# Re-timing the attention output turn and normalisation: new places in the three-bank PSUM ring, later value matmuls, and normalise and low-part steps moved inside the maxima reductions

A Trainium2 kernel in raw Bass, reviewed for correctness before it was run.

## The reference

~~~python
import numpy as np
import jax
import jax.numpy as jnp
def _softmax(x, axis=-1):
    return jax.nn.softmax(x, axis=axis)
def _gelu(x):
    return jax.nn.gelu(x, approximate=True)
def _silu(x):
    return jax.nn.silu(x)
def _sigmoid(x):
    return jax.nn.sigmoid(x)
def _layernorm(x, axis=-1, eps=1e-05):
    m = jnp.mean(x, axis=axis, keepdims=True)
    v = jnp.var(x, axis=axis, keepdims=True)
    return (x - m) / jnp.sqrt(v + eps)
def _scatter_add(tgt, idx, src, axis=0):
    return tgt.at[idx].add(src)
def _segment_sum(src, seg, n):
    return jax.ops.segment_sum(src, seg, n)
kernel_name = 'mk_seq_postln_d1_jaxref_r8_f6368e'
def setup_inputs(seed: int=0):
    np.random.seed(seed)
    _w = jnp.asarray
    def _L0_attn_setup():
        import jax, jax.numpy as jnp
        import numpy as np
        N_HEAD = 16
        N_EMBD = 128
        key = jax.random.key(seed)
        k1, k2 = jax.random.split(key)
        x = jax.random.normal(k1, (2, 256, N_EMBD), dtype=jnp.float32)
        w_qkv = jax.random.normal(k2, (N_EMBD, 3 * N_EMBD), dtype=jnp.float32) * N_EMBD ** (-0.5)
        return {'x': x, 'w_qkv': w_qkv}
    _L0_attn_in = _L0_attn_setup()
    def _L0_ffn_setup():
        import jax, jax.numpy as jnp
        import numpy as np
        DIM = 128
        HIDDEN = 384
        SCALE = 1.0 / 127.0
        def _dequant(w_int, dtype):
            return w_int.astype(dtype) * jnp.asarray(SCALE, dtype)
        key = jax.random.key(seed)
        k_x, k_g, k_u, k_d = jax.random.split(key, 4)
        x = jax.random.normal(k_x, (4, 256, DIM), dtype=jnp.float32)
        w_gate = jax.random.randint(k_g, (HIDDEN, DIM), -127, 128, dtype=jnp.int32)
        w_up = jax.random.randint(k_u, (HIDDEN, DIM), -127, 128, dtype=jnp.int32)
        w_down = jax.random.randint(k_d, (DIM, HIDDEN), -127, 128, dtype=jnp.int32)
        return {'x': x, 'w_gate': w_gate, 'w_up': w_up, 'w_down': w_down}
    _L0_ffn_in = _L0_ffn_setup()
    _d = {'L0_attn_x': _L0_attn_in['x'], 'L0_attn_w_qkv': _L0_attn_in['w_qkv'], 'L0_ffn_w_gate': _L0_ffn_in['w_gate'], 'L0_ffn_w_up': _L0_ffn_in['w_up'], 'L0_ffn_w_down': _L0_ffn_in['w_down']}
    _x0 = _d['L0_attn_x']
    _d['L0_attn_x'] = jax.random.normal(jax.random.fold_in(jax.random.key(seed), 1), (8, 512, 128), dtype=_x0.dtype)
    del _x0
    return _d
def reference(L0_attn_x, L0_attn_w_qkv, L0_ffn_w_gate, L0_ffn_w_up, L0_ffn_w_down):
    def _L0_attn_ref(x, w_qkv):
        import jax, jax.numpy as jnp
        import numpy as np
        N_HEAD = 16
        N_EMBD = 128
        B, T, C = x.shape
        H = N_HEAD
        D = C // H
        qkv = x @ w_qkv
        q, k, v = jnp.split(qkv, 3, axis=2)
        q = q.reshape(B, T, H, D).transpose(0, 2, 1, 3)
        k = k.reshape(B, T, H, D).transpose(0, 2, 1, 3)
        v = v.reshape(B, T, H, D).transpose(0, 2, 1, 3)
        att = jnp.einsum('bhtd,bhsd->bhts', q, k) / np.sqrt(D).astype(np.float32)
        causal = jnp.tril(jnp.ones((T, T), dtype=bool))
        att = jnp.where(causal, att, -jnp.inf)
        att = jax.nn.softmax(att, axis=-1)
        out = jnp.einsum('bhts,bhsd->bhtd', att, v)
        return out.transpose(0, 2, 1, 3).reshape(B, T, C)
    def _L0_ffn_ref(x, w_gate, w_up, w_down):
        import jax, jax.numpy as jnp
        import numpy as np
        DIM = 128
        HIDDEN = 384
        SCALE = 1.0 / 127.0
        def _dequant(w_int, dtype):
            return w_int.astype(dtype) * jnp.asarray(SCALE, dtype)
        wg = _dequant(w_gate, x.dtype)
        wu = _dequant(w_up, x.dtype)
        wd = _dequant(w_down, x.dtype)
        gate = jnp.einsum('bsd,hd->bsh', x, wg)
        up = jnp.einsum('bsd,hd->bsh', x, wu)
        h = jax.nn.silu(gate) * up
        return jnp.einsum('bsh,dh->bsd', h, wd)
    x = L0_attn_x
    x = _layernorm(x + _L0_attn_ref(x, L0_attn_w_qkv), axis=-1)
    x = _layernorm(x + _L0_ffn_ref(x, L0_ffn_w_gate, L0_ffn_w_up, L0_ffn_w_down), axis=-1)
    return x
_drawn_inputs = setup_inputs
def setup_inputs(seed=0):
    import zlib
    import numpy as np
    out = dict(_drawn_inputs(seed))
    spreads = {}
    factors = {}
    for name, (base, spread) in spreads.items():
        noise = np.random.default_rng([zlib.crc32(name.encode()), seed]).standard_normal(out[name].shape)
        drawn = base * np.exp(spread * noise) if base else spread * noise
        out[name] = jnp.asarray(drawn.astype(out[name].dtype))
    for name, factor in factors.items():
        out[name] = (out[name] * factor).astype(out[name].dtype)
    return out
~~~

## The kernel before

This version passed the check below.

~~~python
from contextlib import ExitStack
import concourse.bass as bass
from concourse import mybir
F32 = mybir.dt.float32
F32R = mybir.dt.float32r
BF16 = mybir.dt.bfloat16
I32 = mybir.dt.int32
ALU = mybir.AluOpType
ACT = mybir.ActivationFunctionType
AX = mybir.AxisListType
P = 128
B, T, C = 8, 512, 128
H, D = 16, 8
HID = 384
NB = T // P
HG = 4
NG = H // HG
GROUPS = B * NG
SLOTS = 5
UNITS = 2 * SLOTS
TERMS = 4
KD = TERMS * D
KM = KD + 1
KS = KD + 3
MX = 10
LAG = 2
VW = 32
MASKED = -3.0e38
SM_SCALE = 1.0 / float(D) ** 0.5
W_SCALE = 1.0 / 127.0
EPS = 1e-5
HC = HID // P
SCR = 16 * 4
LOADED = 16 * 4
NM_LOADED = 16 * 2
def key_block_place(hh, j):
    return ((hh, 0), (HG + hh, 0), (2 * HG + hh % 2, 256 * (hh // 2)), (HG + hh, 384))[j]
def max_blocks(k):
    if k < HG:
        return [(k, 3, 0)]
    if k < 2 * HG:
        return [(k - HG, 2, 0), (k - HG, 0, 384)]
    return [(k - 2 * HG, 1, 0), (k - 2 * HG + 2, 1, 256)]
MX_PLACE = (0, 1, 2, 3, 5, 6, 7, 8, 9, 10)
NM_PLACE = 4
OT_PLACE = 11
def attention_ffn(nc, x, w_qkv, w_gate, w_up, w_down, out):
    ctx = ExitStack()
    with ctx:
        def sb(name, shape, dt):
            return ctx.enter_context(nc.sbuf_tensor(name, shape, dt))
        def sem(name):
            return ctx.enter_context(nc.semaphore(name))
        psum = ctx.enter_context(nc.psum_tensor("psum", [P, 8, 512], F32))
        st_ps = [psum[:, 0:2, :], psum[:, 2:4, :]]
        mx_ps = [psum[:, 4, :], psum[:, 5, :], psum[:, 6, :]]
        pv_ps = psum[:, 7, :]
        identf = sb("identf", [P, P], F32)
        tri_f = sb("tri_f", [P, 4, P], F32)
        tri = sb("tri", [P, 4, P], BF16)
        wqkv = sb("wqkv", [P, 3 * C], F32)
        wraw = sb("wraw", [P, 3, HID], I32)
        wdeq = sb("wdeq", [P, 3, HID], F32)
        wT = sb("wT", [P, 3, HID], F32)
        xa = [sb(f"xa{u}", [P, NB, C], F32) for u in range(2)]
        xT = sb("xT", [P, T], F32)
        res = sb("res", [P, B * NB, C], F32)
        parts = sb("parts", [P, 2, 2, T], F32)
        qx = [sb(f"qx{u}", [P, 2 * NG, T], F32) for u in range(2)]
        kx = [sb(f"kx{u}", [P, 2 * NG, T], F32) for u in range(2)]
        vx = [sb(f"vx{u}", [P, NB * H * VW + VW // 2], F32) for u in range(2)]
        nm = [sb(f"nm{u}", [P, HG, 8], F32) for u in range(2)]
        nm_parts = sb("nm_parts", [P, P], F32)
        nm_T = [sb(f"nm_T{u}", [2 * HG * NB, P], F32) for u in range(2)]
        pt = [sb(f"pt{u}", [P, UNITS, 512], F32) for u in range(2)]
        oT = sb("oT", [P, T], F32)
        rsum = sb("rsum", [P, 2 * NB * HG], F32)
        attn = sb("attn", [P, NB, C], F32)
        scr_q = [nc.dram_tensor(f"scr_q{u}", (H * D, TERMS, T), F32, kind="Internal").ap() for u in range(2)]
        scr_k = [nc.dram_tensor(f"scr_k{u}", (H * D, TERMS, T), F32, kind="Internal").ap() for u in range(2)]
        stats = sb("stats", [P, 2, NB, 6], F32)
        mv = sb("mv", [P, 2, NB, 2], F32)
        veps = sb("veps", [P, 2, NB], F32)
        rstd = sb("rstd", [P, 2, NB], F32)
        minus_half = sb("minus_half", [P, NB], F32)
        x1 = [sb(f"x1_{u}", [P, NB, C], F32) for u in range(2)]
        x1T = [sb(f"x1T{u}", [P, T], F32) for u in range(2)]
        sg = [sb(f"sg{u}", [P, T], F32) for u in range(2)]
        hid = sb("hid", [P, HC, T], F32)
        r2 = sb("r2", [P, NB, C], F32)
        yo = [sb(f"yo{u}", [P, NB, C], F32) for u in range(2)]
        x_in = [sem(f"x_in{u}") for u in range(2)]
        res_in = sem("res_in")
        w_in = sem("w_in")
        wff_in = sem("wff_in")
        ident_made = sem("ident_made")
        tri_step = sem("tri_step")
        tri_made = sem("tri_made")
        rows_set = sem("rows_set")
        v_zeroed = sem("v_zeroed")
        v_ones = sem("v_ones")
        small_set = sem("small_set")
        pool_gate = sem("pool_gate")
        dve_gate = sem("dve_gate")
        xt_made = sem("xt_made")
        xt_copied = sem("xt_copied")
        q_made = sem("q_made")
        k_made = sem("k_made")
        v_made = sem("v_made")
        v_copied = sem("v_copied")
        hi_made = sem("hi_made")
        lo_made = sem("lo_made")
        scr_written = sem("scr_written")
        qk_loaded = [[sem(f"qk_loaded{u}{g}") for g in range(NG)] for u in range(2)]
        mx_full = sem("mx_full")
        mx_reduced = sem("mx_reduced")
        nm_made = sem("nm_made")
        nm_hi = sem("nm_hi")
        nm_split = sem("nm_split")
        nm_turned = sem("nm_turned")
        nm_copied = sem("nm_copied")
        nm_loaded = sem("nm_loaded")
        st_full = sem("st_full")
        exp_done = sem("exp_done")
        diag_done = sem("diag_done")
        pv_done = sem("pv_done")
        ot_copied = sem("ot_copied")
        o_turned = sem("o_turned")
        rs_made = sem("rs_made")
        attn_made = sem("attn_made")
        res_made = sem("res_made")
        out_stored = [sem(f"out_stored{u}") for u in range(2)]
        wff_deq = sem("wff_deq")
        wff_turned = sem("wff_turned")
        wff_copied = sem("wff_copied")
        st1_made = sem("st1_made")
        mv1_made = sem("mv1_made")
        ve1_made = sem("ve1_made")
        rstd1_made = sem("rstd1_made")
        x1_made = sem("x1_made")
        x1_turned = sem("x1_turned")
        x1t_copied = sem("x1t_copied")
        gate_full = sem("gate_full")
        up_full = sem("up_full")
        silu_done = sem("silu_done")
        hid_made = sem("hid_made")
        y_full = sem("y_full")
        r2_made = sem("r2_made")
        st2_made = sem("st2_made")
        mv2_made = sem("mv2_made")
        ve2_made = sem("ve2_made")
        rstd2_made = sem("rstd2_made")
        yo_made = sem("yo_made")
        x_v = x.rearrange("b (n p) c -> b p n c", p=P)
        out_v = out.rearrange("b (n p) c -> b p n c", p=P)
        def bodies(eng, body):
            with eng.Fori(0, (B - 2) // 2) as i:
                for u in range(2):
                    body(i, u, True, True)
            body((B - 2) // 2, 0, False, True)
            body((B - 2) // 2, 1, False, False)
        def fills(i, u, n):
            return i + (u + n // NG) // 2 + 1, (u + n // NG) % 2
        def whole_batches(eng, step):
            step(0, 0, True, False)
            with eng.Fori(0, (B - 4) // 2) as i:
                step(2 * i + 1, 1, False, False)
                step(2 * i + 2, 0, False, False)
            step(B - 3, 1, False, False)
            step(B - 2, 0, False, False)
            step(B - 1, 1, False, True)
        block = ctx.enter_context(nc.Block())
        @block.sync
        def _(sp):
            def x_of(b):
                return x_v[bass.ds(b, 1)].rearrange("a p n c -> (a p) n c")
            def write_parts(b, u):
                for n, scr in enumerate((scr_q[u], scr_k[u])):
                    for part, made in enumerate((hi_made, lo_made)):
                        sp.wait_ge(made, 2 * b + n + 1)
                        terms = (scr[:, 2 * part:2 * part + 2, :], scr[:, part::2, :])[n]
                        sp.dma_start(terms, parts[:, n, part, :].unsqueeze(1).to_broadcast([P, 2, T])).then_inc(scr_written, 16)
            def read_rows(b, u, g):
                half, par = g // 2, g % 2
                sp.wait_ge(scr_written, SCR * b + SCR)
                for dst, scr in ((qx[u], scr_q[u]), (kx[u], scr_k[u])):
                    src = scr.rearrange("(a e y d) r t -> a y (d r) e t", a=2, e=2, y=4, d=D)
                    for f in range(2):
                        sp.dma_start(dst[64 * f:64 * f + KD, 2 * g:2 * g + 2, :],
                                     src[half, 2 * f + par]).then_inc(qk_loaded[u][g], 16)
            def load_negmax(m, u, g):
                sp.wait_ge(nm_copied, m + 1)
                for f in range(2):
                    sp.dma_start(qx[u][64 * f + KM:64 * f + KS, 2 * g:2 * g + 2, :]
                                 .rearrange("r e (i q) -> r (e i) q", q=P),
                                 nm_T[g % 2][16 * f:16 * f + 16, :]).then_inc(nm_loaded, 16)
            for u in range(2):
                sp.sem_inc(out_stored[u], 16)
            sp.dma_start(xa[0][:], x_of(0)).then_inc(x_in[0], 16)
            sp.dma_start(wqkv[:], w_qkv).then_inc(w_in, 16)
            sp.dma_start(xa[1][:], x_of(1)).then_inc(x_in[1], 16)
            for n, w in enumerate((w_gate, w_up)):
                sp.dma_start(wraw[:, n, :].rearrange("p (c d) -> p c d", c=HC),
                             w.rearrange("(c p) d -> p c d", p=P)).then_inc(wff_in, 16)
            sp.dma_start(wraw[:, 2, :], w_down).then_inc(wff_in, 16)
            write_parts(0, 0)
            sp.wait_ge(rows_set, 2)
            for g in range(NG):
                read_rows(0, 0, g)
            write_parts(1, 1)
            sp.wait_ge(rows_set, 4)
            load_negmax(0, 0, 0)
            for g in range(2):
                read_rows(1, 1, g)
            load_negmax(1, 0, 1)
            def body(i, u, prep, more):
                b = 2 * i + u
                for n in range(NG):
                    if more or n + 2 < NG:
                        load_negmax(NG * b + n + 2, fills(i, u, n + 2)[1], (n + 2) % NG)
                    if n == 0:
                        if prep:
                            sp.wait_ge(xt_made, b + 1)
                            sp.dma_start(xa[u][:], x_of(b + 2)).then_inc(x_in[u], 16)
                        sp.dma_start(res[:, bass.ds(NB * b, NB), :], x_of(b)).then_inc(res_in, 16)
                        if more:
                            for g in (2, 3):
                                sp.wait_ge(st_full, SLOTS * NG * b)
                                read_rows(b + 1, 1 - u, g)
                    if n == 2 and prep:
                        for g in range(NG):
                            sp.wait_ge(qk_loaded[u][g], LOADED * fills(i, u, 0)[0])
                        write_parts(b + 2, u)
                    if n == 3 and prep:
                        sp.wait_ge(st_full, SLOTS * NG * b + SLOTS * 2)
                        for g in range(2):
                            read_rows(b + 2, u, g)
            bodies(sp, body)
            with sp.Fori(0, B // 2) as i:
                for u in range(2):
                    sp.wait_ge(yo_made, NB * 2 * i + NB * (u + 1))
                    sp.dma_start(out_v[bass.ds(2 * i + u, 1)].rearrange("a p n c -> (a p) n c"),
                                 yo[u][:]).then_inc(out_stored[u], 16)
            for u in range(2):
                sp.wait_ge(out_stored[u], 16 + 16 * (B // 2))
        @block.tensor
        def _(pe):
            turn = [0]
            def next_pair():
                turn[0] += 1
                return st_ps[(turn[0] - 1) % 2]
            def transposes4(dst, src):
                for n in range(NB):
                    last = pe.transpose(dst[:, P * n:P * n + P], src[:, P * n:P * n + P], identf[:])
                return last
            def turn_x(b, i, u, dst):
                pe.wait_ge(x_in[u], 16 * i + 16)
                transposes4(dst, xa[u][:].rearrange("p n c -> p (n c)")).then_inc(xt_made, 1)
            def project_qk(b, pair):
                pe.wait_ge(xt_copied, b + 1)
                for n in range(2):
                    pe.matmul(pair[:, n, :], wqkv[:, C * n:C * n + C], xT[:],
                              start=True, stop=True).then_inc((q_made, k_made)[n], 1)
            def project_v(b, dst):
                pe.wait_ge(xt_copied, b + 1)
                for n in range(NB):
                    last = pe.matmul(dst[:, C * n:C * n + C], xT[:, P * n:P * n + P], wqkv[:, 2 * C:3 * C],
                                     start=True, stop=True)
                last.then_inc(v_made, 1)
            def turn_negmax(m):
                pe.wait_ge(nm_split, m + 1)
                pe.transpose(mx_ps[NM_PLACE % 3][:, 0:P], nm_parts[:], identf[:]).then_inc(nm_turned, 1)
            def turn_out(hf):
                pe.wait_ge(ot_copied, hf + 2)
                transposes4(mx_ps[OT_PLACE % 3], oT[:]).then_inc(o_turned, 1)
            def scores(u, g, s):
                pair = next_pair()
                for bank in (2 * s, 2 * s + 1):
                    blocks = [(hh, j) for hh in range(HG) for j in range(NB) if key_block_place(hh, j)[0] == bank]
                    for n, (hh, j) in enumerate(blocks):
                        col, width, at = key_block_place(hh, j)[1], T - P * j, 64 * (hh % 2)
                        last = pe.matmul(pair[:, bank % 2, col:col + width],
                                         kx[u][at:at + KS, 2 * g + hh // 2, P * j:P * j + P].bitcast(F32R),
                                         qx[u][at:at + KS, 2 * g + hh // 2, P * j:T].bitcast(F32R),
                                         start=(n == 0), stop=(n == len(blocks) - 1), skip_group_check=True)
                last.then_inc(st_full, 1)
            def maxima(u, g, k):
                bank, at = mx_ps[MX_PLACE[k] % 3], 64 * (k % 2)
                blocks = max_blocks(k)
                for n, (hh, i, col) in enumerate(blocks):
                    width = P * (i + 1)
                    pe.matmul(bank[:, col:col + width],
                              qx[u][at:at + KM, 2 * g + hh // 2, P * i:P * i + P].bitcast(F32R),
                              kx[u][at:at + KM, 2 * g + hh // 2, 0:width].bitcast(F32R),
                              start=(n == 0), stop=False, skip_group_check=True)
                diag = [(col + P * i) // P for _, i, col in blocks]
                diagonal = bank.rearrange("p (m c) -> p m c", c=P)[:, diag[0]:NB:max(1, diag[-1] - diag[0]), :]
                for part in range(2):
                    dst = diagonal[:, :, 64 * part:64 * part + 64]
                    mask = tri[at:at + 64, 2 + part, 0:64 * len(diag)].rearrange("p (m c) -> p m c", c=64)
                    last = pe.matmul(dst, tri[at:at + 64, part, :], mask, start=False, stop=(part == 1),
                                     skip_group_check=True)
                last.then_inc(mx_full, 1)
            def values(G, u, g, j):
                half, par = g // 2, g % 2
                pe.wait_ge(diag_done, NB * G + (1, 2, 4, 3)[j])
                for hh in range(HG):
                    bank, col = key_block_place(hh, j)
                    at = (j * H + 8 * half + 2 * hh + par) * VW + (VW // 2) * (1 - par)
                    last = pe.matmul(pv_ps[VW * hh:VW * hh + VW, P * j:T], vx[u][:, at:at + VW],
                                     pt[g % 2][:, bank, col:col + T - P * j], start=(j == 0 and par == 0),
                                     stop=(j == NB - 1 and par == 1), skip_group_check=True)
                if j == NB - 1:
                    last.then_inc(pv_done, 1)
            def group(G, S=None, M=None, NM=None, PV=None, before=None, X=None, OT=None, after_ot=None):
                for s in range(SLOTS):
                    if S is not None:
                        u, g, freed = S
                        if s == 0:
                            pe.wait_ge(nm_loaded, NM_LOADED * G + NM_LOADED)
                            for sem_, value in freed:
                                pe.wait_ge(sem_, value)
                        elif s == SLOTS - 1 and X is not None:
                            pe.wait_ge(exp_done, SLOTS * G + SLOTS - 1)
                        elif not (isinstance(G, int) and G == 0 and s == 1):
                            pe.wait_ge(exp_done, SLOTS * G + s - 1)
                        else:
                            pe.wait_ge(wff_copied, 3)
                        scores(u, g, s)
                    if M is not None:
                        m, um, gm, filled = M
                        if s == 0:
                            pe.wait_ge(qk_loaded[um][gm], LOADED * filled)
                        for k in (2 * s, 2 * s + 1):
                            if not (isinstance(m, int) and m == 0 and k < 3):
                                if k < 2:
                                    pe.wait_ge(mx_reduced, MX * m - 1 + k)
                                elif k == 2 and before is not None:
                                    pe.wait_ge(*before)
                                elif k == 6 and NM is not None:
                                    pe.wait_ge(nm_copied, NM + 1)
                                elif k > 2:
                                    pe.wait_ge(mx_reduced, MX * m + (1, 3, 4, 4, 5, 6, 7)[k - 3])
                            maxima(um, gm, k)
                    if s == 1 and NM is not None:
                        pe.wait_ge(mx_reduced, MX * M[0] + 2 if M is not None else MX * GROUPS)
                        turn_negmax(NM)
                    if PV is not None and s < 3:
                        b, u, n = PV
                        if s == 0:
                            pe.wait_ge(exp_done, SLOTS * (G - 1) + SLOTS)
                            if n == 0:
                                pe.wait_ge(v_copied, b + 1)
                            if n % 2 == 0:
                                pe.wait_ge(ot_copied, 2 * b + n // 2 + 1)
                        for j in ((0,), (1,), (2, 3))[s]:
                            values(G - 1, u, n, j)
                    if s == 3 and X is not None:
                        pe.wait_ge(exp_done, SLOTS * G + 3)
                        X(next_pair())
                    if s == SLOTS - 1 and OT is not None:
                        pe.wait_ge(mx_reduced, MX * M[0] + 8 if M is not None else MX * GROUPS)
                        if M is None and OT == 2 * B - 1:
                            pe.wait_ge(attn_made, 2 * B)
                        turn_out(OT)
            pe.wait_ge(ident_made, 1)
            pair = next_pair()
            turn_x(0, 0, 0, pair[:, 0, :])
            pe.wait_ge(w_in, 16)
            project_qk(0, next_pair())
            pair = next_pair()
            project_v(0, pair[:, 0, :])
            turn_x(1, 0, 1, pair[:, 1, :])
            pe.wait_ge(lo_made, 2)
            project_qk(1, next_pair())
            pe.wait_ge(wff_deq, 3)
            pe.wait_ge(v_copied, 1)
            pe.wait_ge(xt_copied, 2)
            pair = next_pair()
            for n in range(3):
                if n == 2:
                    pe.wait_ge(lo_made, 4)
                    pair = next_pair()
                for c in range(HC):
                    last = pe.transpose(pair[:, n % 2, P * c:P * c + P], wdeq[:, n, P * c:P * c + P], identf[:])
                last.then_inc(wff_turned, 1)
            pe.wait_ge(rows_set, 2)
            pe.wait_ge(tri_made, 4)
            group(-2, M=(0, 0, 0, 1))
            group(-1, M=(1, 0, 1, 1), NM=0)
            group(0, S=(0, 0, [(wff_copied, 2)]), M=(2, 0, 2, 1), NM=1)
            pe.wait_ge(rows_set, 4)
            def body(i, u, prep, more):
                b = 2 * i + u
                def take_v_x(pair):
                    project_v(b + 1, pair[:, 0, :])
                    if prep:
                        turn_x(b + 2, i + 1, u, pair[:, 1, :])
                for n in range(NG):
                    G = NG * b + n + 1
                    S = M = X = None
                    if more or n + 1 < NG:
                        freed = [(exp_done, SLOTS * G - 1)]
                        if n == 1 and more:
                            freed = [(v_copied, b + 2)] + ([(xt_copied, b + 3)] if prep else [])
                        if n == 2 and prep:
                            freed = [(lo_made, 2 * b + 6)]
                        S = (fills(i, u, n + 1)[1], (n + 1) % NG, freed)
                    if more or n + 1 + LAG < NG:
                        filled, um = fills(i, u, n + 1 + LAG)
                        M = (G + LAG, um, (n + 1 + LAG) % NG, filled)
                    if n == 0 and more:
                        X = take_v_x
                    if n == 1 and prep:
                        def X(pair):
                            project_qk(b + 2, pair)
                    group(G, S, M, G + 1 if more or n + 2 < NG else None, (b, u, n),
                          (attn_made, 2 * b + 1 + n // 2) if n % 2 == 0 else None, X,
                          2 * b + n // 2 if n % 2 else None)
            bodies(pe, body)
            def turn_x1(c, u):
                pe.wait_ge(x1_made, NB * c + NB)
                if not (isinstance(c, int) and c == 0):
                    pe.wait_ge(x1t_copied, c)
                transposes4(psum[:, 0, :], x1[u][:].rearrange("p n c -> p (n c)")).then_inc(x1_turned, 1)
            def ffn(c, u, first, last_one):
                pe.wait_ge(x1t_copied, c + 1)
                for m in range(HC):
                    k = HC * u + m
                    if not (first and m < 2):
                        pe.wait_ge(silu_done, HC * c + m - 1)
                        pe.wait_ge(hid_made, HC * c + m - 1)
                    pe.matmul(psum[:, 1 + k % 2, :], wT[:, 0, P * m:P * m + P], x1T[u][:],
                              start=True, stop=True).then_inc(gate_full, 1)
                    pe.matmul(psum[:, 3 + k % 2, :], wT[:, 1, P * m:P * m + P], x1T[u][:],
                              start=True, stop=True).then_inc(up_full, 1)
                if not last_one:
                    turn_x1(c + 1, 1 - u)
                if not first:
                    pe.wait_ge(r2_made, c)
                for m in range(HC):
                    pe.wait_ge(hid_made, HC * c + m + 1)
                    for n in range(NB):
                        last = pe.matmul(psum[:, 5, C * n:C * n + C], hid[:, m, P * n:P * n + P],
                                         wT[:, 2, P * m:P * m + P], start=(m == 0 and n == 0),
                                         stop=(m == HC - 1 and n == NB - 1), skip_group_check=True)
                last.then_inc(y_full, 1)
            turn_x1(0, 0)
            whole_batches(pe, ffn)
        @block.scalar
        def _(act):
            copy = ACT.Copy
            turn = [0]
            def next_pair():
                turn[0] += 1
                return st_ps[(turn[0] - 1) % 2]
            def copy_xt(b, src):
                act.wait_ge(xt_made, b + 1)
                if not (isinstance(b, int) and b == 0):
                    act.wait_ge(k_made, b)
                    act.wait_ge(v_made, b)
                act.activation(xT[:], src, copy).then_inc(xt_copied, 1)
            def first_parts(b, pair):
                for n in range(2):
                    act.wait_ge((q_made, k_made)[n], b + 1)
                    if n == 0 and not (isinstance(b, int) and b == 0):
                        act.wait_ge(scr_written, SCR * b)
                    act.activation(parts[:, n, 0, :].bitcast(F32R), pair[:, n, :], copy).then_inc(hi_made, 1)
            def copy_v(b, u, src):
                act.wait_ge(v_made, b + 1)
                if not (isinstance(b, int) and b < 2):
                    act.wait_ge(pv_done, NG * b - NG)
                v_at = vx[u][:, 0:NB * H * VW].rearrange("p (n h w) -> p n h w", n=NB, h=H)
                act.activation(v_at[:, :, :, VW // 2:VW // 2 + D], src.rearrange("p (n h d) -> p n h d", n=NB, h=H),
                               copy).then_inc(v_copied, 1)
            def exp_slot(G, g, s):
                act.wait_ge(st_full, SLOTS * G + s + 1)
                if s == 0 and not (isinstance(G, int) and G < 2):
                    act.wait_ge(pv_done, G - 1)
                act.activation(pt[g % 2][:, 2 * s:2 * s + 2, :], next_pair(), ACT.Exp,
                               scale=SM_SCALE).then_inc(exp_done, 1)
            def copy_negmax(m, g):
                act.wait_ge(nm_turned, m + 1)
                if not (isinstance(m, int) and m < 2):
                    act.wait_ge(nm_loaded, NM_LOADED * (m - 1))
                act.activation(nm_T[g % 2][:], mx_ps[NM_PLACE % 3][0:2 * HG * NB, 0:P], copy).then_inc(nm_copied, 1)
            def copy_out(hf):
                act.wait_ge(pv_done, 2 * hf + 2)
                if not (isinstance(hf, int) and hf == 0):
                    act.wait_ge(o_turned, hf + 1)
                act.activation(oT[:], pv_ps, copy).then_inc(ot_copied, 1)
            act.sem_inc(ot_copied, 1)
            act.sem_inc(o_turned, 1)
            copy_xt(0, next_pair()[:, 0, :])
            first_parts(0, next_pair())
            pair = next_pair()
            act.wait_ge(v_ones, 2)
            copy_v(0, 0, pair[:, 0, :])
            copy_xt(1, pair[:, 1, :])
            first_parts(1, next_pair())
            pair = next_pair()
            for n in range(3):
                if n == 2:
                    pair = next_pair()
                act.wait_ge(wff_turned, n + 1)
                act.activation(wT[:, n, :], pair[:, n % 2, 0:HID], copy).then_inc(wff_copied, 1)
            copy_negmax(0, 0)
            for s in range(SLOTS):
                exp_slot(0, 0, s)
                if s == 1:
                    copy_negmax(1, 1)
            def body(i, u, prep, more):
                b = 2 * i + u
                for n in range(NG):
                    G = NG * b + n + 1
                    for s in range(SLOTS):
                        if more or n + 1 < NG:
                            exp_slot(G, (n + 1) % NG, s)
                        if s == 1 and (more or n + 2 < NG):
                            copy_negmax(G + 1, n)
                        if s == 3:
                            if n == 0 and more:
                                pair = next_pair()
                                copy_v(b + 1, 1 - u, pair[:, 0, :])
                                if prep:
                                    copy_xt(b + 2, pair[:, 1, :])
                            if n == 1 and prep:
                                first_parts(b + 2, next_pair())
                            if n % 2 == 1:
                                copy_out(2 * b + n // 2)
            bodies(act, body)
            def copy_x1t(c, u):
                act.wait_ge(x1_turned, c + 1)
                if not (isinstance(c, int) and c < 2):
                    act.wait_ge(up_full, HC * c - HC)
                act.activation(x1T[u][:], psum[:, 0, :], copy).then_inc(x1t_copied, 1)
            def ffn(c, u, first, last_one):
                for m in range(HC):
                    k = HC * u + m
                    act.wait_ge(gate_full, HC * c + m + 1)
                    if not (first and m < 2):
                        act.wait_ge(hid_made, HC * c + m - 1)
                    act.activation(sg[k % 2][:], psum[:, 1 + k % 2, :], ACT.Silu).then_inc(silu_done, 1)
                if not last_one:
                    copy_x1t(c + 1, 1 - u)
            copy_x1t(0, 0)
            whole_batches(act, ffn)
        @block.vector
        def _(dve):
            turn = [0]
            def low_parts(b, pair):
                for n in range(2):
                    dve.wait_ge(hi_made, 2 * b + n + 1)
                    dve.tensor_tensor(parts[:, n, 1, :].bitcast(F32R), pair[:, n, :], parts[:, n, 0, :],
                                      ALU.subtract).then_inc(lo_made, 1)
            def reduce_group(M, g):
                best = nm[g % 2]
                for k in range(MX):
                    if k == 0 and not (isinstance(M, int) and M < 2):
                        dve.wait_ge(nm_split, M - 1)
                    dve.wait_ge(mx_full, MX * M + k + 1)
                    bank = mx_ps[MX_PLACE[k] % 3]
                    if k < HG:
                        dst, src = best[:, k, 6:7], bank
                    elif k < 2 * HG:
                        dst, src = best[:, k - HG, 0:4], bank.rearrange("p (j c) -> p j c", j=4)
                    else:
                        dst = best[:, k - 2 * HG::2, 4]
                        src = bank.rearrange("p (e c) -> p e c", e=2)
                    dve.tensor_reduce(dst, src, AX.X, ALU.max, negate=True).then_inc(mx_reduced, 1)
                dve.wait_ge(mx_reduced, MX * M + 2 * HG)
                dve.tensor_reduce(best[:, :, 5], best[:, :, 0:3], AX.X, ALU.min).then_inc(nm_made, 1)
            def normalise(hf, half, b):
                dve.wait_ge(o_turned, hf + 2)
                turned = mx_ps[OT_PLACE % 3]
                dve.reciprocal(rsum[:], turned.rearrange("p (r w) -> p r w", w=VW // 2)[:, :, D]).then_inc(rs_made, 1)
                if half == 0:
                    dve.wait_ge(res_made, b + 1)
                dve.wait_ge(rs_made, hf + 1)
                dve.tensor_tensor(attn[:, :, 64 * half:64 * half + 64].rearrange("p n (r d) -> p n r d", d=D),
                                  turned.rearrange("p (n r w) -> p n r w", n=NB, w=VW // 2)[:, :, :, 0:D],
                                  rsum[:].rearrange("p (n r) -> p n r", n=NB).unsqueeze(3)
                                  .to_broadcast([P, NB, 2 * HG, D]), ALU.mult).then_inc(attn_made, 1)
            dve.sem_inc(attn_made, 1)
            dve.memset(qx[0][:], 0.0).then_inc(rows_set, 1)
            low_parts(0, st_ps[1])
            low_parts(1, st_ps[1])
            for M in range(LAG + 1):
                reduce_group(M, M)
            turn[0] = 6 + SLOTS
            def body(i, u, prep, more):
                b = 2 * i + u
                for n in range(NG):
                    G = NG * b + n + 1
                    last = not more and n + 1 == NG
                    if more or n + 1 + LAG < NG:
                        reduce_group(G + LAG, (n + 1 + LAG) % NG)
                    if not last:
                        turn[0] += SLOTS
                    if n == 0 and more:
                        turn[0] += 1
                    if n == 1 and prep:
                        low_parts(b + 2, st_ps[(turn[0] - 1) % 2])
                        turn[0] += 1
                    if n % 2 == 1 and not last:
                        normalise(2 * b + n // 2, n // 2, b)
            bodies(dve, body)
            def norm_stats(src, k, st_made, mv_made, count):
                for n in range(NB):
                    dve.bn_stats(stats[:, k, n, :], src(n)).then_inc(st_made, 1)
                dve.wait_ge(st_made, count)
                dve.sem_inc(dve_gate, 1)
                for n in range(NB):
                    dve.bn_aggr(mv[:, k, n, :], stats[:, k, n, :]).then_inc(mv_made, 1)
            def stats1(c):
                dve.wait_ge(res_made, c + 2)
                if not (isinstance(c, int) and c == 0):
                    dve.wait_ge(ve1_made, c)
                    dve.wait_ge(x1_made, NB * c)
                norm_stats(lambda n: res[:, bass.ds(NB * c + n, 1), :].rearrange("p a c -> p (a c)"), 0, st1_made,
                           mv1_made, NB * c + NB)
            def norm1(c, u):
                dve.wait_ge(rstd1_made, c + 1)
                if not (isinstance(c, int) and c < 2):
                    dve.wait_ge(x1_turned, c - 1)
                    dve.wait_ge(r2_made, c - 1)
                for n in range(NB):
                    dve.tensor_scalar(x1[u][:, n, :], res[:, bass.ds(NB * c + n, 1), :].rearrange("p a c -> p (a c)"),
                                      mv[:, 0, n, 0:1], rstd[:, 0, n:n + 1], ALU.subtract, ALU.mult).then_inc(x1_made, 1)
            def ffn(c, u, first, last_one):
                for m in range(HC):
                    k = HC * u + m
                    dve.wait_ge(silu_done, HC * c + m + 1)
                    dve.wait_ge(up_full, HC * c + m + 1)
                    if not first and m == 0:
                        dve.wait_ge(y_full, c)
                    dve.tensor_tensor(hid[:, m, :], psum[:, 3 + k % 2, :], sg[k % 2][:], ALU.mult).then_inc(hid_made, 1)
                    if m == 0 and not last_one:
                        norm1(c + 1, 1 - u)
                if not (last_one or isinstance(c, int) and c == B - 2):
                    stats1(c + 2)
                dve.wait_ge(y_full, c + 1)
                if not first:
                    dve.wait_ge(yo_made, NB * c)
                dve.tensor_tensor(r2[:].rearrange("p n c -> p (n c)"), psum[:, 5, :],
                                  x1[u][:].rearrange("p n c -> p (n c)"), ALU.add).then_inc(r2_made, 1)
                dve.wait_ge(r2_made, c + 1)
                norm_stats(lambda n: r2[:, n, :], 1, st2_made, mv2_made, NB * c + NB)
            stats1(0)
            norm1(0, 0)
            stats1(1)
            normalise(2 * B - 1, 1, B - 1)
            whole_batches(dve, ffn)
        @block.gpsimd
        def _(pool):
            pool.sem_inc(res_made, 1)
            pool.memset(identf[:], 0.0).then_inc(small_set, 1)
            pool.wait_ge(small_set, 1)
            pool.affine_select(out=identf[:], in_=identf[:], pattern=[[-1, P]], compare_op=ALU.not_equal, fill=1.0,
                               base=0, channel_multiplier=1).then_inc(ident_made, 1)
            pool.memset(tri_f[:], 0.0).then_inc(small_set, 1)
            pool.wait_ge(ident_made, 1)
            pool.memset(kx[0][:], 1.0).then_inc(rows_set, 1)
            pool.wait_ge(small_set, 2)
            pool.wait_ge(rows_set, 2)
            n = 0
            for f in range(2):
                half = tri_f[64 * f:64 * f + 64]
                for part in range(2):
                    pool.affine_select(out=half[:, part, :], in_=half[:, part, :], pattern=[[-1, P]],
                                       compare_op=ALU.not_equal, fill=1.0, base=64 * part,
                                       channel_multiplier=1).then_inc(tri_step, 1)
                    for m in range(2):
                        keys = half[:, 2 + part, 64 * m:64 * m + 64]
                        pool.affine_select(out=keys, in_=keys, pattern=[[-1, 64]], compare_op=ALU.is_ge, fill=MASKED,
                                           base=0, channel_multiplier=1).then_inc(tri_step, 1)
                n += 6
                pool.wait_ge(tri_step, n)
                pool.affine_select(out=half[:, 3, :], in_=half[:, 3, :], pattern=[[0, P]], compare_op=ALU.not_equal,
                                   fill=MASKED, base=-63, channel_multiplier=1).then_inc(tri_step, 1)
                row = half[:, 1, 0:64]
                pool.affine_select(out=row, in_=row, pattern=[[0, 64]], compare_op=ALU.not_equal,
                                   fill=1.0, base=-63, channel_multiplier=1).then_inc(tri_step, 1)
                last = half[:, 1, 64:P]
                pool.affine_select(out=last, in_=last, pattern=[[1, 64]], compare_op=ALU.not_equal,
                                   fill=0.0, base=-126, channel_multiplier=1).then_inc(tri_step, 1)
                n += 3
            pool.wait_ge(tri_step, n)
            for part in range(4):
                pool.tensor_scalar(tri[:, part, :], tri_f[:, part, :], 1.0, 0.0, ALU.mult, ALU.add).then_inc(tri_made, 1)
            pool.memset(minus_half[:], -0.5).then_inc(small_set, 1)
            pool.memset(nm_parts[:], 0.0).then_inc(small_set, 1)
            for u in range(2):
                pool.memset(vx[u][:], 0.0).then_inc(v_zeroed, 1)
                pool.wait_ge(v_zeroed, u + 1)
                pool.memset(vx[u][:, 0:NB * H * VW].rearrange("p (s w) -> p s w", w=VW)[:, :, VW // 2 + D:VW // 2 + D + 1],
                            1.0).then_inc(v_ones, 1)
            pool.wait_ge(wff_in, 48)
            for n in range(3):
                pool.tensor_scalar(wdeq[:, n, :], wraw[:, n, :], W_SCALE, 0.0, ALU.mult, ALU.add).then_inc(wff_deq, 1)
            pool.wait_ge(wff_deq, 3)
            pool.memset(qx[1][:], 0.0).then_inc(rows_set, 1)
            pool.memset(kx[1][:], 1.0).then_inc(rows_set, 1)
            pool.wait_ge(rows_set, 4)
            pool.wait_ge(small_set, 4)
            def split_negmax(M, g):
                def rows(part):
                    return nm_parts[:, 0:32].rearrange("p (f r e i) -> p e f r i", f=2, r=2, e=2)[:, :, :, part, :]
                best = nm[g % 2][:, :, 3:7].rearrange("p (e f) i -> p e f i", e=2)
                pool.wait_ge(nm_made, M + 1)
                pool.wait_ge(mx_reduced, MX * M + MX)
                if not (isinstance(M, int) and M == 0):
                    pool.wait_ge(nm_turned, M)
                pool.sem_inc(pool_gate, 1)
                pool.tensor_scalar(rows(0).bitcast(F32R), best, 1.0, 0.0, ALU.mult, ALU.add).then_inc(nm_hi, 1)
                pool.wait_ge(nm_hi, M + 1)
                pool.tensor_tensor(rows(1), best, rows(0), ALU.subtract).then_inc(nm_split, 1)
            def clear_diagonal(G, g, s):
                for j in {1: (0,), 3: (1, 3), 4: (2,)}[s]:
                    bank, col = key_block_place(0, j)
                    step = 256 if j == 2 else 512
                    blocks = (pt[g % 2][:].rearrange("p b q -> p (b q)")[:, 512 * bank:512 * bank + HG * step]
                              .rearrange("p (h q) -> p h q", h=HG)[:, :, col:col + P])
                    pool.wait_ge(exp_done, SLOTS * G + s + 1)
                    pool.sem_inc(pool_gate, 1)
                    pool.affine_select(out=blocks, in_=blocks, pattern=[[0, HG], [1, P]], compare_op=ALU.is_ge,
                                       fill=0.0, base=0, channel_multiplier=-1).then_inc(diag_done, 1)
            def add_attention(b):
                pool.wait_ge(res_in, 16 * b + 16)
                pool.wait_ge(attn_made, 2 * b + 3)
                x_b = res[:, bass.ds(NB * b, NB), :]
                pool.tensor_tensor(x_b, x_b, attn[:], ALU.add).then_inc(res_made, 1)
            split_negmax(0, 0)
            split_negmax(1, 1)
            for s in (1, 3, 4):
                clear_diagonal(0, 0, s)
            split_negmax(2, 0)
            def body(i, u, prep, more):
                b = 2 * i + u
                for n in range(NG):
                    G = NG * b + n + 1
                    if more or n + 1 < NG:
                        for s in (1, 3, 4):
                            clear_diagonal(G, (n + 1) % NG, s)
                    if more or n + 1 + LAG < NG:
                        split_negmax(G + LAG, (n + 1 + LAG) % NG)
                if more:
                    add_attention(b)
            bodies(pool, body)
            def inverse_deviation(c, k, mv_made, ve_made, rstd_made):
                pool.wait_ge(mv_made, NB * c + NB)
                pool.sem_inc(pool_gate, 1)
                pool.tensor_scalar(veps[:, k, :], mv[:, k, :, 1], 1.0, EPS, ALU.mult, ALU.add).then_inc(ve_made, 1)
                pool.wait_ge(ve_made, c + 1)
                pool.tensor_tensor(rstd[:, k, :], veps[:, k, :], minus_half[:], ALU.pow).then_inc(rstd_made, 1)
            def norm2(c, u):
                pool.wait_ge(rstd2_made, c + 1)
                if not (isinstance(c, int) and c < 2):
                    pool.wait_ge(out_stored[u], 8 * (c - u) + 16)
                pool.sem_inc(pool_gate, 1)
                for n in range(NB):
                    pool.tensor_scalar(yo[u][:, n, :], r2[:, n, :], mv[:, 1, n, 0:1], rstd[:, 1, n:n + 1],
                                       ALU.subtract, ALU.mult).then_inc(yo_made, 1)
            def ffn(c, u, first, last_one):
                if not (last_one or isinstance(c, int) and c == B - 2):
                    inverse_deviation(c + 2, 0, mv1_made, ve1_made, rstd1_made)
                inverse_deviation(c, 1, mv2_made, ve2_made, rstd2_made)
                norm2(c, u)
            inverse_deviation(0, 0, mv1_made, ve1_made, rstd1_made)
            inverse_deviation(1, 0, mv1_made, ve1_made, rstd1_made)
            add_attention(B - 1)
            whole_batches(pool, ffn)
_INS = ["L0_attn_x", "L0_attn_w_qkv", "L0_ffn_w_gate", "L0_ffn_w_up", "L0_ffn_w_down"]
def kernel(**inputs):
    import numpy as np
    import concourse.bacc as bacc
    from concourse.bass_utils import run_bass_kernel_spmd
    nc = bacc.Bacc("TRN2", target_bir_lowering=False, num_devices=1)
    arrays, args = {}, []
    for name in _INS:
        a = np.ascontiguousarray(inputs[name])
        arrays[name] = a
        args.append(nc.dram_tensor(name, a.shape, mybir.dt.from_np(a.dtype), kind="ExternalInput").ap())
    out = nc.dram_tensor("out", (B, T, C), F32, kind="ExternalOutput").ap()
    attention_ffn(nc, *args, out)
    return run_bass_kernel_spmd(nc, [arrays], core_ids=[0]).results[0]["out"]
~~~

## The change

The change takes the output transpose off the tail of each odd group and gives it place 5 in the rotating PSUM ring, in the middle of the following even group. The vector engine then normalises between two maxima reductions. Value matmuls move to slots 1, 2 and 4, `copy_out` runs after the last exp of a group, and the low parts of the next projection are taken after the eighth reduction. A dummy first half, made from an `oT` filled with ones, keeps every loop trip identical and replaces the hand-set starting counts.

~~~diff
--- before.py
+++ after.py
@@ -40,11 +40,11 @@
         return [(k, 3, 0)]
     if k < 2 * HG:
         return [(k - HG, 2, 0), (k - HG, 0, 384)]
     return [(k - 2 * HG, 1, 0), (k - 2 * HG + 2, 1, 256)]
-MX_PLACE = (0, 1, 2, 3, 5, 6, 7, 8, 9, 10)
+MX_PLACE = (0, 1, 2, 3, 6, 7, 8, 9, 10, 11)
 NM_PLACE = 4
-OT_PLACE = 11
+OT_PLACE = 5
 def attention_ffn(nc, x, w_qkv, w_gate, w_up, w_down, out):
     ctx = ExitStack()
     with ctx:
         def sb(name, shape, dt):
@@ -311,9 +311,9 @@
                                      pt[g % 2][:, bank, col:col + T - P * j], start=(j == 0 and par == 0),
                                      stop=(j == NB - 1 and par == 1), skip_group_check=True)
                 if j == NB - 1:
                     last.then_inc(pv_done, 1)
-            def group(G, S=None, M=None, NM=None, PV=None, before=None, X=None, OT=None, after_ot=None):
+            def group(G, S=None, M=None, NM=None, PV=None, X=None, OT=None):
                 for s in range(SLOTS):
                     if S is not None:
                         u, g, freed = S
                         if s == 0:
@@ -332,38 +332,34 @@
                         if s == 0:
                             pe.wait_ge(qk_loaded[um][gm], LOADED * filled)
                         for k in (2 * s, 2 * s + 1):
                             if not (isinstance(m, int) and m == 0 and k < 3):
-                                if k < 2:
-                                    pe.wait_ge(mx_reduced, MX * m - 1 + k)
-                                elif k == 2 and before is not None:
-                                    pe.wait_ge(*before)
-                                elif k == 6 and NM is not None:
+                                if k == 5 and NM is not None:
                                     pe.wait_ge(nm_copied, NM + 1)
-                                elif k > 2:
-                                    pe.wait_ge(mx_reduced, MX * m + (1, 3, 4, 4, 5, 6, 7)[k - 3])
+                                elif k == 6 and OT is not None:
+                                    pe.wait_ge(attn_made, OT + 2)
+                                elif k != 5:
+                                    pe.wait_ge(mx_reduced, MX * m + (-2, -1, 0, 1, 4, 0, 3, 5, 6, 7)[k])
                             maxima(um, gm, k)
                     if s == 1 and NM is not None:
                         pe.wait_ge(mx_reduced, MX * M[0] + 2 if M is not None else MX * GROUPS)
                         turn_negmax(NM)
-                    if PV is not None and s < 3:
+                    if s == 2 and OT is not None:
+                        pe.wait_ge(mx_reduced, MX * M[0] + 3 if M is not None else MX * GROUPS)
+                        turn_out(OT)
+                    if PV is not None and s in (1, 2, 4):
                         b, u, n = PV
-                        if s == 0:
+                        if s == 1:
                             pe.wait_ge(exp_done, SLOTS * (G - 1) + SLOTS)
                             if n == 0:
                                 pe.wait_ge(v_copied, b + 1)
                             if n % 2 == 0:
                                 pe.wait_ge(ot_copied, 2 * b + n // 2 + 1)
-                        for j in ((0,), (1,), (2, 3))[s]:
+                        for j in {1: (0,), 2: (1,), 4: (2, 3)}[s]:
                             values(G - 1, u, n, j)
                     if s == 3 and X is not None:
                         pe.wait_ge(exp_done, SLOTS * G + 3)
                         X(next_pair())
-                    if s == SLOTS - 1 and OT is not None:
-                        pe.wait_ge(mx_reduced, MX * M[0] + 8 if M is not None else MX * GROUPS)
-                        if M is None and OT == 2 * B - 1:
-                            pe.wait_ge(attn_made, 2 * B)
-                        turn_out(OT)
             pe.wait_ge(ident_made, 1)
             pair = next_pair()
             turn_x(0, 0, 0, pair[:, 0, :])
             pe.wait_ge(w_in, 16)
@@ -413,12 +409,13 @@
                         X = take_v_x
                     if n == 1 and prep:
                         def X(pair):
                             project_qk(b + 2, pair)
-                    group(G, S, M, G + 1 if more or n + 2 < NG else None, (b, u, n),
-                          (attn_made, 2 * b + 1 + n // 2) if n % 2 == 0 else None, X,
-                          2 * b + n // 2 if n % 2 else None)
+                    group(G, S, M, G + 1 if more or n + 2 < NG else None, (b, u, n), X,
+                          None if n % 2 else 2 * b + n // 2 - 1)
             bodies(pe, body)
+            pe.wait_ge(attn_made, 2 * B)
+            turn_out(2 * B - 1)
             def turn_x1(c, u):
                 pe.wait_ge(x1_made, NB * c + NB)
                 if not (isinstance(c, int) and c == 0):
                     pe.wait_ge(x1t_copied, c)
@@ -485,13 +482,10 @@
                     act.wait_ge(nm_loaded, NM_LOADED * (m - 1))
                 act.activation(nm_T[g % 2][:], mx_ps[NM_PLACE % 3][0:2 * HG * NB, 0:P], copy).then_inc(nm_copied, 1)
             def copy_out(hf):
                 act.wait_ge(pv_done, 2 * hf + 2)
-                if not (isinstance(hf, int) and hf == 0):
-                    act.wait_ge(o_turned, hf + 1)
+                act.wait_ge(o_turned, hf + 1)
                 act.activation(oT[:], pv_ps, copy).then_inc(ot_copied, 1)
-            act.sem_inc(ot_copied, 1)
-            act.sem_inc(o_turned, 1)
             copy_xt(0, next_pair()[:, 0, :])
             first_parts(0, next_pair())
             pair = next_pair()
             act.wait_ge(v_ones, 2)
@@ -525,10 +519,10 @@
                                 if prep:
                                     copy_xt(b + 2, pair[:, 1, :])
                             if n == 1 and prep:
                                 first_parts(b + 2, next_pair())
-                            if n % 2 == 1:
-                                copy_out(2 * b + n // 2)
+                    if n % 2 == 1:
+                        copy_out(2 * b + n // 2)
             bodies(act, body)
             def copy_x1t(c, u):
                 act.wait_ge(x1_turned, c + 1)
                 if not (isinstance(c, int) and c < 2):
@@ -552,11 +546,15 @@
                 for n in range(2):
                     dve.wait_ge(hi_made, 2 * b + n + 1)
                     dve.tensor_tensor(parts[:, n, 1, :].bitcast(F32R), pair[:, n, :], parts[:, n, 0, :],
                                       ALU.subtract).then_inc(lo_made, 1)
-            def reduce_group(M, g):
+            def reduce_group(M, g, after_k5=None, after_k7=None):
                 best = nm[g % 2]
                 for k in range(MX):
+                    if k == 6 and after_k5 is not None:
+                        after_k5()
+                    if k == 8 and after_k7 is not None:
+                        after_k7()
                     if k == 0 and not (isinstance(M, int) and M < 2):
                         dve.wait_ge(nm_split, M - 1)
                     dve.wait_ge(mx_full, MX * M + k + 1)
                     bank = mx_ps[MX_PLACE[k] % 3]
@@ -575,15 +573,16 @@
                 turned = mx_ps[OT_PLACE % 3]
                 dve.reciprocal(rsum[:], turned.rearrange("p (r w) -> p r w", w=VW // 2)[:, :, D]).then_inc(rs_made, 1)
                 if half == 0:
                     dve.wait_ge(res_made, b + 1)
-                dve.wait_ge(rs_made, hf + 1)
+                dve.wait_ge(rs_made, hf + 2)
                 dve.tensor_tensor(attn[:, :, 64 * half:64 * half + 64].rearrange("p n (r d) -> p n r d", d=D),
                                   turned.rearrange("p (n r w) -> p n r w", n=NB, w=VW // 2)[:, :, :, 0:D],
                                   rsum[:].rearrange("p (n r) -> p n r", n=NB).unsqueeze(3)
                                   .to_broadcast([P, NB, 2 * HG, D]), ALU.mult).then_inc(attn_made, 1)
-            dve.sem_inc(attn_made, 1)
             dve.memset(qx[0][:], 0.0).then_inc(rows_set, 1)
+            dve.memset(oT[:], 1.0).then_inc(ot_copied, 1)
+            dve.sem_inc(rs_made, 1)
             low_parts(0, st_ps[1])
             low_parts(1, st_ps[1])
             for M in range(LAG + 1):
                 reduce_group(M, M)
@@ -592,19 +591,21 @@
                 b = 2 * i + u
                 for n in range(NG):
                     G = NG * b + n + 1
                     last = not more and n + 1 == NG
+                    def normalise_half():
+                        normalise(2 * b + n // 2 - 1, (n // 2 + 1) % 2, b)
+                    def next_low_parts():
+                        low_parts(b + 2, st_ps[turn[0] % 2])
+                    turn[0] += SLOTS - 1
                     if more or n + 1 + LAG < NG:
-                        reduce_group(G + LAG, (n + 1 + LAG) % NG)
-                    if not last:
-                        turn[0] += SLOTS
-                    if n == 0 and more:
+                        reduce_group(G + LAG, (n + 1 + LAG) % NG, None if n % 2 else normalise_half,
+                                     next_low_parts if n == 1 and prep else None)
+                    elif n % 2 == 0:
+                        normalise_half()
+                    turn[0] += 1
+                    if n == 0 and more or n == 1 and prep:
                         turn[0] += 1
-                    if n == 1 and prep:
-                        low_parts(b + 2, st_ps[(turn[0] - 1) % 2])
-                        turn[0] += 1
-                    if n % 2 == 1 and not last:
-                        normalise(2 * b + n // 2, n // 2, b)
             bodies(dve, body)
             def norm_stats(src, k, st_made, mv_made, count):
                 for n in range(NB):
                     dve.bn_stats(stats[:, k, n, :], src(n)).then_inc(st_made, 1)
~~~

## The check

The check is the build for the chip, then a run in the instruction-level simulator with its race detector on. The run must end, and the outputs must be finite and agree with the reference within bounds. The ways it can end:

A. it passes
B. a data race: two accesses to the same memory (SBUF, PSUM or DRAM) that nothing orders, a PSUM bank conflict among them
C. a semaphore race: a wait that different increments can meet, or an increment or clear that is not ordered with a wait and can change what the wait sees
D. deadlock or hang: instructions wait on each other for ever, whether the build finds the cycle, the simulator stops, or the run times out
E. NaN or inf turns up in an output or on the way
F. wrong values: finite, but they differ from the reference by more than the check allows
G. a read of memory that was never written or still holds another tile's data, or an access out of bounds
H. the build refuses the kernel: no space, an operand or instruction that the hardware rules do not allow, or a check of the builder such as low-precision accumulation
I. the chip stops the program with an error

## The review, before the run

**PSUM ring (banks 4 to 6).** The new order per group is k0:0, k1:1, k2:2, k3:0, NM:1, OT:2, k4:0, k5:1, k6:2, k7:0, k8:1, k9:2.
- The tuple `(-2, -1, 0, 1, 4, 0, 3, 5, 6, 7)` names the reduction that freed each bank. For example, k0 needs the previous group's k7 (10m-2), k4 needs k3 (+4), and k9 needs k6 (+7).
- k5 waits on `nm_copied`. In group -2, which has no NM, k4's +4 wait already covers k1.
- k6 waits on `attn_made, OT + 2`, after both reads of bank 2.
- `turn_out` waits for +3 (k2 reduced). `turn_negmax` waits for +2 (k1 reduced). Safe.

**`oT`, `ot_copied`, `o_turned`.** The memset gives `ot_copied` 1, and `copy_out(hf)` raises it to hf+2. `turn_out(hf)` waits for hf+2 and raises `o_turned` to hf+2.
- `copy_out(hf)` waits for `o_turned` hf+1, so the first ACT write of `oT` follows the dummy transpose.
- DVE and ACT both increment `ot_copied`, but that chain orders them. Final values are 17 and 17. Safe.

**`attn_made`, `res_made`.** The dummy gives 1, and hf gives hf+2. `add_attention(b)` waits for 2b+3, which is hf = 2b+1. The final `turn_out(15)` waits for 16, which is hf = 14. Safe.

**Deadlock.**
- `add_attention(b-1)` now needs normalise(2b-1), which sits in DVE body b after k5 of group 4b+3.
- Up to that point PE needs `nm_split` 4b+3, `diag_done` for group 4b and `nm_copied` 4b+3. Pool issues its part before `add_attention(b-1)`, and ACT reaches `copy_negmax` after exp slot 1. No cycle.
- The last batch (M None at n = 2) takes the `elif` branch. `normalise(15)` follows `turn_out(15)`.

**`low_parts`.** The X pair has index t+4. `turn[0] += SLOTS - 1` and then `st_ps[turn[0] % 2]` pick that pair. `(lo_made, 2 * b + 6)` still guards its reuse. PE needs only 6 and 7 reductions for k8 and k9, and DVE has done 8. Safe.

**`pv_ps` and `pt`.** Values wait for `ot_copied` at n even. `exp_slot` waits for `pv_done`. Moving the values to slots 1, 2 and 4 keeps both. Safe.

**`rsum` and `rs_made`: the least trusted place.** `normalise` writes `rsum` with `dve.reciprocal(...).then_inc(rs_made, 1)`. It then reads `rsum` in the `tensor_tensor` behind `dve.wait_ge(rs_made, hf + 2)`.
- Two compensations were made for the new start. The first call is now hf = -1, which by itself makes the count after reciprocal hf equal to hf+2. In addition `dve.sem_inc(rs_made, 1)` starts the count at 1.
- The real value after reciprocal hf is therefore 1 + (hf+2) = hf+3.
- At hf = -1 the wait asks for 1, which the `sem_inc` supplied before the reciprocal was issued. At hf = 0 it asks for 2, which the dummy's reciprocal supplied. Every call is one short, up to hf = 15 (asks 17, needs 18).

Nothing else orders the pair. With half 0, `res_made` comes from Pool and does not depend on the reciprocal. With half 1 there is no other wait at all.

The Trainium skill's VectorE page says the DRAIN between vector instructions does not make a same-engine read after write safe, and that a semaphore is needed. The kernel follows that rule elsewhere, as in `dve.wait_ge(mx_reduced, MX * M + 2 * HG)` and `dve.wait_ge(r2_made, c + 1)`. In the version before, `hf + 1` with a zero start was exact.

The multiply can start while the reciprocal is still writing `rsum`. A race detector should report this at the dummy call in batch 0. It is a plain data race: all `rs_made` increments come from DVE in order, so the semaphore itself is not ambiguous. If the simulator runs DVE strictly in order, the numbers would still come out right.

**Numerics.** The arithmetic on real data is unchanged. The dummy's reciprocal is of 1.0, and its written half is overwritten before `add_attention(0)` reads it.

A 8%, B 83%, C 3%, D 2%, E 1%, F 2%, G 0.5%, H 0.3%, I 0.2%

Forecast: B

## The result

The version failed with a data race.

~~~text
RaceCondition: Single-core race (core 0)
READ(rsum) without proper synchronization with prior op WRITE(rsum) which is DVE instruction #46, but this READ is only synchronized with DVE instructions through #43.
Prior Instruction I-3427 : DVE Reciprocal wait:S[o_turned]>=R[DVE_tmp_3424] out=[dt.float32@rsum_set:[[32, 128], [1, 32]]] in=[dt.float32@psum_set+3080:[[4096, 128], [16, 32]]]  update:S[rs_made]++1
Current Instruction I-3429 : DVE TensorTensor wait:S[rs_made]>=R[DVE_tmp_3424] out=[dt.float32@attn_set+64:[[512, 128], [128, 4], [1, 64]]] in=[dt.float32@psum_set+3072:[[4096, 128], [16, 32], [1, 8]], dt.float32@rsum_set:[[32, 128], [1, 32], [0, 8]]] op=AluOpType.mult  update:S[attn_made]++1
~~~

## The repair

A later version passed the same check. Against the failing version:

~~~diff
--- before.py
+++ after.py
@@ -581,7 +581,6 @@
                                   .to_broadcast([P, NB, 2 * HG, D]), ALU.mult).then_inc(attn_made, 1)
             dve.memset(qx[0][:], 0.0).then_inc(rows_set, 1)
             dve.memset(oT[:], 1.0).then_inc(ot_copied, 1)
-            dve.sem_inc(rs_made, 1)
             low_parts(0, st_ps[1])
             low_parts(1, st_ps[1])
             for M in range(LAG + 1):
~~~

## Why

`normalise` has two vector instructions that share `rsum`. The first is `dve.reciprocal(rsum[:], ...)`, which ends in `.then_inc(rs_made, 1)`. The second is the `dve.tensor_tensor` that multiplies by `rsum`. Between them the intended order is `dve.wait_ge(rs_made, hf + 2)`, and no other line orders the pair.

The change added a dummy first half, `hf = -1`. Before, the first call was `hf = 0` and the wait was `hf + 1`, with the count starting at 0. With the dummy, reciprocal `hf` is the (hf + 2)th one, so `hf + 2` alone is the exact correction. The change also added `dve.sem_inc(rs_made, 1)` before the loop, which corrects for the dummy a second time.

| hf | count before its reciprocal | wait asks | count after |
|---|---|---|---|
| -1 | 1 | 1 | 2 |
| 0 | 2 | 2 | 3 |
| 15 | 17 | 17 | 18 |

In every call the wait is already met before the reciprocal of that call has completed. At the dummy call it is met by the `sem_inc`; from `hf = 0` on it orders the multiply after the previous reciprocal, not after the one it reads.

The message fits the first call, in batch 0 with n = 0. The output `attn_set+64` is `half = 1`, which `(n // 2 + 1) % 2` gives for n = 0. `psum_set+3072` is the start of bank 6, where `OT_PLACE % 3 = 2` points.

Counting DVE operations, with waits and the `sem_inc` left out and starting at 1, gives:
- two memsets, then four `low_parts` subtractions, up to 6;
- three `reduce_group` calls of eleven, up to 39;
- k0 to k5 of the next group, 40 to 45;
- the reciprocal, 46.

That is the `#46` of the message. `#43` is then k3's reduction. It is what DVE learns through `mx_full` of k5: PE issued k5 after k4 had waited for `MX * m + 4`, the completion of k3. Counting from 0 with the `sem_inc` included gives the same two instructions.

Both waits in the message compare with the same register, `R[DVE_tmp_3424]`, because `o_turned` and `rs_made` are both waited to `hf + 2`. For `o_turned` that number is right, since its only increments are the transposes, with the dummy's first. `rs_made` carries one more.

The repair deletes `dve.sem_inc(rs_made, 1)`. Then the count after reciprocal `hf` is `hf + 2` and before it `hf + 1`, so the wait can be met only by the reciprocal it guards. At the end 17 reciprocals meet the last wait of 17. `rs_made` is waited on nowhere else. This restores the missing order and does not merely quiet the detector.

The repair is that one line, so the ring places, the moved value matmuls, the moved `low_parts`, the ones in `oT` and the removed starting counts on ACT had nothing to do with the failure. The later version keeps them all and passed.

The report shows only the first call. That the later calls were equally unordered follows from the arithmetic and was not reported. The run also does not settle whether the outputs would have been wrong with the detector off.

## On a chip

It could do harm: the Trainium skill's page "VectorE: DVE Perf Modes" reports stale reads on trn2 between two consecutive vector operations with no semaphore wait on the producer, and here a stale `rsum` would leave attention unnormalised at `hf = 0`, where it still holds the dummy's ones, and from `hf = 1` on would scale it by the reciprocals of the previous half's row sums. The dummy call itself would not show, since the half of `attn` it writes is overwritten before `add_attention(0)` reads it. The page did not measure this exact pair, a 32-column reciprocal followed by a broadcast multiply, and no run on a chip is shown.

## The review in hindsight

The review was right, and in the place it trusted least. The deciding step was to carry the starting count and the shifted first index together: "The real value after reciprocal hf is therefore 1 + (hf+2) = hf+3", against a wait of `hf + 2`. It then checked that neither `res_made` nor any other wait could stand in for the missing order, and that the semaphore itself was unambiguous, which separated B from C.

It also named the dummy call in batch 0 as the first report, and the instruction count in the message agrees. Its other sections found the ring, the `oT` chain and the deadlock paths safe, and the passing version keeps that code unchanged. No real flaw is visible in it.

## What to carry to other kernels

When a dummy first trip is added so that loop trips become identical, recount each semaphore on that path: the dummy's own increment, any hand-set starting count and any shift in the wait all move the same number, and only one correction is due. For each wait, write the count just before its producer and just after it; the wait must ask for more than the first. A count that starts too high lets its wait pass early instead of blocking, so a run that ends does not show that the wait is right. Two vector instructions in program order still need a wait from which the first one's completion follows, or an explicit drain between them, when the second reads what the first wrote.
